# A change to a kernel

A Trainium2 kernel in raw Bass. Each change is traced through the code before it is run; then its result is given, and at the end why.

## The inputs

From the reference program:

~~~python
kernel_name = 'mk_xattn_seq_d2_seqx_r2_1d3305'
~~~

The reference program's inputs, by name, type and shape:

~~~text
x: float32 [16, 512, 512]
ctx_1024: float32 [16, 120, 512]
L0_xattn_W_q: float32 [512, 128]
L0_xattn_W_k: float32 [512, 128]
L0_xattn_W_v: float32 [512, 128]
L0_xattn_W_o: float32 [128, 512]
L0_xattn_w1: float32 [512, 512]
L0_xattn_b1: float32 [512]
L0_xattn_w2: float32 [512, 512]
L0_xattn_b2: float32 [512]
~~~

## The kernel

This version passes the check below. Parts that the changes do not touch are left out, as marked.

~~~python
import concourse.bass as bass
from concourse import mybir
from concourse.alu_op_type import AluOpType
from contextlib import ExitStack
BATCHES, QUERIES, DIM, KEYS = 16, 512, 512, 120
HEADS, HEAD_DIM = 8, 16
PART = 128
CHUNKS = DIM // PART
TILES = QUERIES // PART
PROJ = HEADS * HEAD_DIM
HALF = HEADS // 2
SCALE = HEAD_DIM ** -0.5
PAIRS = HEADS // 2
PAIR_ROWS = 2 * HEAD_DIM
HALVES = [slice(0, QUERIES // 2), slice(QUERIES // 2, QUERIES)]
SWAP_HEADS = [(r + HEAD_DIM) % PAIR_ROWS for r in range(PAIR_ROWS)]
STACK = 3 * PAIR_ROWS
STACK_MAX = STACK + HEADS
HEAD_ORDER = [0, 2, 4, 6, 1, 3, 5, 7]
def cross_attention_ffn_attention(nc, xT_d, ctx_d, ctxT_d, wq_d, wk_d, wv_d, wo_d, w1T_d, b1_d, w2T_d, b2_d,
                                  ident_d, pair_rows_d, max_rows_d, outT_d):
    fp32, fp32r = mybir.dt.float32, mybir.dt.float32r
    ACT, AX = mybir.ActivationFunctionType, mybir.AxisListType
    ADD, SUB, MULT = AluOpType.add, AluOpType.subtract, AluOpType.mult
    with ExitStack() as ctx:
        def sb(name, shape, dt=fp32):
            return ctx.enter_context(nc.sbuf_tensor(name, shape, dt))
        def bank(name):
            return ctx.enter_context(nc.psum_tensor(name, [PART, 512], fp32))
        def sem(name):
            return ctx.enter_context(nc.semaphore(name))
        def split(name, shape):
            return sb(name + "_hi", shape, fp32r), sb(name + "_lo", shape, fp32r)
# ... lines 34 to 44 left out
        pair_rows = sb("pair_rows", [PART, 2])
# ... lines 46 to 51 left out
        keys_hi, keys_lo = split("keys", [KEYS, DIM])
        k_parts = sb("k_parts", [STACK, PAIRS, KEYS], fp32r)
        k_stack = sb("k_stack", [PART, HEADS, KEYS], fp32r)
        v_ones = sb("v_ones", [KEYS, HEADS, PAIR_ROWS])
        q_stack = sb("q_stack", [PART, PAIRS, QUERIES], fp32r)
# ... lines 57 to 68 left out
        x2T = sb("x2T", [PART, CHUNKS, QUERIES])
# ... lines 70 to 74 left out
        late_probsT_hi, late_probsT_lo = split("late_probsT", [KEYS, QUERIES])
        outT = sb("outT", [PART, CHUNKS, QUERIES])
        w1T, w2T = x2T, outT
        late = [bank(f"late{i}") for i in range(2)]
        early = [bank(f"early{i}") for i in range(4)]
        evens = bank("evens")
        odds = bank("odds")
        masks_loaded = sem("masks_loaded")
        kv_weights_loaded = sem("kv_weights_loaded")
        wq_loaded = sem("wq_loaded")
        small_loaded = sem("small_loaded")
        ffn_loaded = sem("ffn_loaded")
        first_x_loaded = [sem(f"first_x_loaded{c}") for c in range(CHUNKS)]
        x_loaded = [sem(f"x_loaded{p}") for p in range(2)]
# ... lines 89 to 102 left out
        k_mm = sem("k_mm")
        v_mm = sem("v_mm")
        k_rounded = sem("k_rounded")
        k_split = sem("k_split")
        v_copied = sem("v_copied")
        k_built = sem("k_built")
        q_mm = sem("q_mm")
        q_rounded = sem("q_rounded")
        q_split = sem("q_split")
        q_stacked = sem("q_stacked")
# ... lines 113 to 118 left out
        pv_mm = sem("pv_mm")
# ... lines 120 to 129 left out
        x1_done = sem("x1_done")
# ... lines 131 to 147 left out
        out_mm = sem("out_mm")
        out_done = sem("out_done")
        block = ctx.enter_context(nc.Block())
        def run_steps(engine, step):
            step(-1, 1, has_late=False)
            step(0, 0, first=True)
            with engine.Fori(0, BATCHES // 2 - 2) as pair:
                step(pair, 1)
                step(pair + 1, 0)
            step(BATCHES // 2 - 2, 1)
            step(BATCHES // 2 - 1, 0, has_next=False)
            step(BATCHES // 2 - 1, 1, has_early=False)
        @block.sync
        def _(sp):
            def load_x(b, p):
                sp.dma_start(xT[p][:, :, :], xT_d[bass.ds(b, 1)].rearrange("o p c q -> p (o c) q")).then_inc(x_loaded[p], 16)
            def load_early_keysT(b):
                sp.dma_start(early_keysT[:, :, :], ctxT_d[bass.ds(b, 1)].rearrange("o p c k -> p (o c) k")).then_inc(early_keysT_loaded, 16)
            def load_late_keysT(b):
                sp.dma_start(late_keysT[:, :, :], ctxT_d[bass.ds(b, 1)].rearrange("o p c k -> p (o c) k")).then_inc(late_keysT_loaded, 16)
            def load_keys(b, p):
                sp.dma_start(keys[p][:, :], ctx_d[bass.ds(b, 1)].rearrange("o k d -> k (o d)")).then_inc(keys_loaded[p], 16)
            sp.dma_start(wk[:, :, :], wk_d).then_inc(kv_weights_loaded, 16)
            load_early_keysT(0)
            sp.dma_start(wv[:, :, :], wv_d).then_inc(kv_weights_loaded, 16)
            sp.dma_start(wq[:, :, :], wq_d).then_inc(wq_loaded, 16)
            for c in range(CHUNKS):
                sp.dma_start(xT[0][:, c, :], xT_d[0, :, c, :]).then_inc(first_x_loaded[c], 16)
            sp.dma_start(pair_rows[:, :], pair_rows_d).then_inc(masks_loaded, 16)
            sp.dma_start(max_rows[:, :], max_rows_d).then_inc(masks_loaded, 16)
            sp.dma_start(ident[:, :], ident_d).then_inc(small_loaded, 16)
            sp.dma_start(wo[:, :], wo_d).then_inc(small_loaded, 16)
            sp.dma_start(b1[:, :], b1_d).then_inc(small_loaded, 16)
            sp.dma_start(b2[:, :], b2_d).then_inc(small_loaded, 16)
            load_x(1, 1)
            sp.dma_start(w1T[:, :, :], w1T_d).then_inc(ffn_loaded, 16)
            sp.wait_ge(v_mm, 1)
            load_early_keysT(1)
            load_late_keysT(0)
            sp.dma_start(w2T[:, :, :], w2T_d).then_inc(ffn_loaded, 16)
            load_keys(0, 0)
            load_keys(1, 1)
            def step(pair, p, loads=True, last=False):
                b = 2 * pair + p
                if loads:
                    sp.wait_ge(v_mm, b + 2)
                    load_early_keysT(b + 2)
                    sp.wait_ge(x1_done, CHUNKS * b + CHUNKS)
                    load_x(b + 2, p)
                if not last:
                    sp.wait_ge(late_score_mm, b + 1)
                    load_late_keysT(b + 1)
                for c in range(CHUNKS):
                    sp.wait_ge(out_done, CHUNKS * b + c + 1)
                    sp.dma_start(outT_d[bass.ds(b, 1), :, c, :].rearrange("o p q -> p (o q)"), outT[:, c, :]).then_inc(out_stored, 16)
                if loads:
                    load_keys(b + 2, p)
            step(0, 0)
            with sp.Fori(0, BATCHES // 2 - 2) as pair:
                step(pair, 1)
                step(pair + 1, 0)
            step(BATCHES // 2 - 2, 1)
            step(BATCHES // 2 - 1, 0, loads=False)
            step(BATCHES // 2 - 1, 1, loads=False, last=True)
            sp.wait_ge(out_stored, 16 * CHUNKS * BATCHES)
        @block.gpsimd
        def _(pool):
            nc.gpsimd.memset(v_ones[:, :, :], 1.0).then_inc(ones_set, 1)
            pool.wait_ge(masks_loaded, 32)
            nc.gpsimd.tensor_copy(k_stack[:, :, :], max_rows[:, :].unsqueeze(2).to_broadcast([PART, HEADS, KEYS])).then_inc(pool_ready, 1)
            pool.wait_ge(pool_ready, 1)
            def split_x(n, p):
                pool.wait_ge(x_rounded, n)
                nc.gpsimd.tensor_tensor(xT_lo[:, :, :], xT[p][:, :, :], xT_hi[:, :, :].bitcast(fp32), SUB).then_inc(x_split, 1)
                pool.wait_ge(x_split, n + 1)
            def step(pair, p, has_late=True, has_early=True, first=False, has_next=True):
                b = 2 * pair + p
                a = b + 1
                if has_early:
                    pool.wait_ge(k_split, a + 1)
                    stack = k_stack[0:STACK, :, :].rearrange("r (pair odd) k -> r pair odd k", odd=2)
                    for odd in range(2):
                        rows = pair_rows[0:STACK, odd:odd + 1].unsqueeze(2).to_broadcast([STACK, PAIRS, KEYS])
                        nc.gpsimd.tensor_tensor(stack[:, :, odd, :], k_parts[:, :, :].bitcast(fp32), rows, MULT).then_inc(k_built, 1)
                        pool.wait_ge(k_built, 2 * a + odd + 1)
                if has_early and has_next:
                    split_x(a + 1, p)
                if not has_late:
                    pool.wait_ge(ffn_loaded, 32)
                    nc.gpsimd.tensor_copy(w2T_hi[:, :, :], w2T[:, :, :]).then_inc(w2_split, 1)
                    pool.wait_ge(w2_split, 1)
                    nc.gpsimd.tensor_tensor(w2T_lo[:, :, :], w2T[:, :, :], w2T_hi[:, :, :].bitcast(fp32), SUB).then_inc(w2_split, 1)
                    pool.wait_ge(w2_split, 2)
                if has_late:
                    pool.wait_ge(keys_rounded, b + 1)
                    nc.gpsimd.tensor_tensor(keys_lo[:, :], keys[p][:, :], keys_hi[:, :].bitcast(fp32), SUB).then_inc(keys_split, 1)
                    pool.wait_ge(keys_split, b + 1)
                if has_early:
                    for c in range(CHUNKS):
                        pool.wait_ge(x1_rounded, CHUNKS * a + c + 1)
                        nc.gpsimd.tensor_tensor(x1T_lo[:, c, :], x1T[:, c, :], x1T_hi[:, c, :].bitcast(fp32), SUB).then_inc(x1_split, 1)
                    pool.wait_ge(x1_split, CHUNKS * (a + 1))
            run_steps(pool, step)
        @block.scalar
        def _(act):
            act.wait_ge(ones_set, 1)
            act.wait_ge(masks_loaded, 32)
            def step(pair, p, has_late=True, has_early=True, first=False, has_next=True):
                b = 2 * pair + p
                a = b + 1
                def round_k():
                    act.wait_ge(k_mm, a + 1)
                    for pair_ in range(PAIRS):
                        last = nc.scalar.copy(k_parts[0:PAIR_ROWS, pair_, :], evens[PAIR_ROWS * pair_:PAIR_ROWS * (pair_ + 1), 0:KEYS])
                    last.then_inc(k_rounded, 1)
                def copy_v():
                    act.wait_ge(v_mm, a + 1)
                    if has_late:
                        act.wait_ge(pv_mm, 2 * a)
                    halves = early[0][0:KEYS, 0:PROJ].rearrange("k (pair odd d) -> k pair odd d", odd=2, d=HEAD_DIM)
                    pairs = v_ones[:, :, :].rearrange("k (pair odd) c -> k pair odd c", odd=2)
                    nc.scalar.copy(pairs[:, :, 0, 0:HEAD_DIM], halves[:, :, 0, :])
                    nc.scalar.copy(pairs[:, :, 1, HEAD_DIM:2 * HEAD_DIM], halves[:, :, 1, :]).then_inc(v_copied, 1)
                def round_q():
                    act.wait_ge(q_mm, a + 1)
                    for pair_ in range(PAIRS):
                        nc.scalar.copy(q_stack[0:PAIR_ROWS, pair_, :], odds[PAIR_ROWS * pair_:PAIR_ROWS * (pair_ + 1), :]).then_inc(q_rounded, 1)
                def relu(c):
                    act.wait_ge(up_mm, CHUNKS * b + c + 1)
                    if first and c == 0:
                        act.wait_ge(small_loaded, 16 * 4)
                    if c >= 2 or not first:
                        act.wait_ge(h_split, CHUNKS * b + c - 1)
                    nc.scalar.activation(hT[:, c % 2, :], late[c % 2][:, :], ACT.Relu, bias=b1[:, c:c + 1])
                    nc.scalar.activation(hT_hi[:, c, :], late[c % 2][:, :], ACT.Relu, bias=b1[:, c:c + 1]).then_inc(h_rounded, 1)
                def stack_maxima():
                    act.wait_ge(maxT_mm, a + 1)
                    for half in range(2):
                        nc.scalar.copy(q_stack[STACK:STACK_MAX, 2 * half:2 * half + 2, :],
                                       evens[STACK:STACK_MAX, :].unsqueeze(1).to_broadcast([HEADS, 2, QUERIES])).then_inc(max_stacked, 1)
                def exp(i):
                    act.wait_ge(score_mm, HEADS * a + i + 1)
                    nc.scalar.activation(probs[:, HEAD_ORDER[i], :], early[i % 4][0:KEYS, :], ACT.Exp, scale=SCALE).then_inc(exp_done, 1)
                def late_exps():
                    act.wait_ge(late_max_done, b + 1)
                    for t in range(TILES):
                        nc.scalar.activation(late_probs[:, t, :], late[0][:, t * KEYS:(t + 1) * KEYS], ACT.Exp,
                                             bias=late_neg_max[:, t:t + 1], accum_out=late_sum[:, t:t + 1]).then_inc(late_exp_done, 1)
                def round_late_probsT():
                    act.wait_ge(late_T_mm, b + 1)
                    nc.scalar.copy(late_probsT_hi[:, :], late[1][0:KEYS, :]).then_inc(late_T_rounded, 1)
                def part_evens():
                    act.wait_ge(pv_mm, 2 * a + 1)
                    nc.scalar.activation(even_sum[:, :], evens[:, :], ACT.Identity, scale=pair_rows[:, 1:2]).then_inc(even_sum_done, 1)
                    nc.scalar.activation(even_numer[:, :], evens[:, :], ACT.Identity, scale=pair_rows[:, 0:1]).then_inc(even_numer_done, 1)
                def round_attn(half):
                    act.wait_ge(attn_done, 2 * a + half + 1)
                    nc.scalar.copy(attnT_hi[:, HALVES[half]], attnT[:, HALVES[half]]).then_inc(attn_rounded, 1)
                def round_x1(c):
                    act.wait_ge(x1_done, CHUNKS * a + c + 1)
                    nc.scalar.copy(x1T_hi[:, c, :], x1T[:, c, :]).then_inc(x1_rounded, 1)
                if has_early and has_late:
                    round_q()
                if has_early:
                    round_k()
                    copy_v()
                if not has_late:
                    round_q()
                if has_late:
                    for c in range(CHUNKS):
                        relu(c)
                if has_early:
                    stack_maxima()
                    for i in range(HEADS):
                        exp(i)
                    part_evens()
                    round_attn(0)
                    round_attn(1)
                if has_late:
                    late_exps()
                if has_early:
                    round_x1(0)
                    round_x1(1)
                    round_x1(2)
                if has_late:
                    round_late_probsT()
                if has_early:
                    round_x1(3)
            run_steps(act, step)
        @block.vector
        def _(dve):
            nc.vector.memset(neg_max[:, :, :], 0.0).then_inc(dve_ready, 1)
            dve.wait_ge(dve_ready, 1)
            dve.wait_ge(wq_loaded, 16)
            nc.vector.tensor_copy(wq_hi[:, :, :], wq[:, :, :]).then_inc(wq_split, 1)
            dve.wait_ge(wq_split, 1)
            nc.vector.tensor_tensor(wq_lo[:, :, :], wq[:, :, :], wq_hi[:, :, :].bitcast(fp32), SUB).then_inc(wq_split, 1)
            for c in range(CHUNKS):
                dve.wait_ge(first_x_loaded[c], 16)
                nc.vector.tensor_copy(xT_hi[:, c, :], xT[0][:, c, :]).then_inc(first_x_rounded, 1)
                dve.wait_ge(first_x_rounded, c + 1)
                last = nc.vector.tensor_tensor(xT_lo[:, c, :], xT[0][:, c, :], xT_hi[:, c, :].bitcast(fp32), SUB)
            last.then_inc(x_split, 1)
            def split_wo():
                dve.wait_ge(small_loaded, 16 * 4)
                nc.vector.tensor_copy(wo_hi[:, :], wo[:, :]).then_inc(wo_split, 1)
                dve.wait_ge(wo_split, 1)
                nc.vector.tensor_tensor(wo_lo[:, :], wo[:, :], wo_hi[:, :].bitcast(fp32), SUB).then_inc(wo_split, 1)
            def step(pair, p, has_late=True, has_early=True, first=False, has_next=True):
                b = 2 * pair + p
                a = b + 1
                pa = 1 - p
                def split_k():
                    dve.wait_ge(k_rounded, a + 1)
                    for pair_ in range(PAIRS):
                        nc.vector.tensor_tensor(k_parts[2 * PAIR_ROWS:STACK, pair_, :], evens[PAIR_ROWS * pair_:PAIR_ROWS * (pair_ + 1), 0:KEYS],
                                                k_parts[0:PAIR_ROWS, pair_, :].bitcast(fp32), SUB)
                    nc.vector.tensor_copy(k_parts[PAIR_ROWS:2 * PAIR_ROWS, :, :].bitcast(fp32),
                                          k_parts[0:PAIR_ROWS, :, :].bitcast(fp32)).then_inc(k_split, 1)
                def split_q():
                    for pair_ in range(PAIRS):
                        dve.wait_ge(q_rounded, PAIRS * a + pair_ + 1)
                        last = nc.vector.tensor_tensor(q_stack[PAIR_ROWS:2 * PAIR_ROWS, pair_, :], odds[PAIR_ROWS * pair_:PAIR_ROWS * (pair_ + 1), :],
                                                       q_stack[0:PAIR_ROWS, pair_, :].bitcast(fp32), SUB)
                    last.then_inc(q_split, 1)
                def stack_q():
                    nc.vector.tensor_copy(q_stack[2 * PAIR_ROWS:STACK, :, :], q_stack[0:PAIR_ROWS, :, :].bitcast(fp32)).then_inc(q_stacked, 1)
                def round_x():
                    dve.wait_ge(x_loaded[p], 16 * (pair + 1 + p))
                    nc.vector.tensor_copy(xT_hi[:, :, :], xT[p][:, :, :]).then_inc(x_rounded, 1)
                def split_w1():
                    dve.wait_ge(ffn_loaded, 32)
                    nc.vector.tensor_copy(w1T_hi[:, :, :], w1T[:, :, :]).then_inc(w1_split, 1)
                    dve.wait_ge(w1_split, 1)
                    nc.vector.tensor_tensor(w1T_lo[:, :, :], w1T[:, :, :], w1T_hi[:, :, :].bitcast(fp32), SUB).then_inc(w1_split, 1)
                def round_keys():
                    dve.wait_ge(keys_loaded[p], 16 * (pair + 1))
                    nc.vector.tensor_copy(keys_hi[:, :], keys[p][:, :]).then_inc(keys_rounded, 1)
                def maxima(i):
                    t, half = i // 2, i % 2
                    dve.wait_ge(rank_mm, HEADS * a + i + 1)
                    scores = early[i % 4][:, 0:HALF * KEYS].rearrange("q (h k) -> q h k", k=KEYS)
                    at = STACK + HALF * half
                    nc.vector.reduce_max(neg_max[:, t, at:at + HALF], scores, AX.X, negate=True).then_inc(max_done, 1)
                def split_h(c):
                    dve.wait_ge(h_rounded, CHUNKS * b + c + 1)
                    nc.vector.tensor_tensor(hT_lo[:, c, :], hT[:, c % 2, :], hT_hi[:, c, :].bitcast(fp32), SUB).then_inc(h_split, 1)
                def x2(c):
                    dve.wait_ge(down_mm, CHUNKS * b + c + 1)
                    nc.vector.scalar_tensor_tensor(x2T[:, c, :], late[c % 2][:, :], b2[:, c:c + 1], x1T[:, c, :], ADD, ADD).then_inc(x2_done, 1)
                def late_maxima():
                    dve.wait_ge(late_score_mm, b + 1)
                    scores = late[0][:, 0:TILES * KEYS].rearrange("q (t k) -> q t k", k=KEYS)
                    nc.vector.reduce_max(late_neg_max[:, :], scores, AX.X, negate=True).then_inc(late_max_done, 1)
                def late_normalise():
                    dve.wait_ge(late_exp_done, TILES * (b + 1))
                    nc.vector.reciprocal(late_inv[:, :], late_sum[:, :]).then_inc(late_inv_done, 1)
                    dve.wait_ge(late_inv_done, b + 1)
                    nc.vector.tensor_tensor(late_norm[:, :, :], late_probs[:, :, :],
                                            late_inv[:, :].unsqueeze(2).to_broadcast([PART, TILES, KEYS]), MULT).then_inc(late_norm_done, 1)
                def split_late_probsT():
                    dve.wait_ge(late_T_rounded, b + 1)
                    nc.vector.tensor_tensor(late_probsT_lo[:, :], late[1][0:KEYS, :], late_probsT_hi[:, :].bitcast(fp32), SUB).then_inc(late_T_split, 1)
                def merge_heads():
                    dve.wait_ge(pv_mm, 2 * a + 2)
                    dve.wait_ge(even_sum_done, a + 1)
                    nc.vector.scalar_tensor_tensor(swapped_sum[:, :], odds[:, :], pair_rows[:, 0:1], even_sum[:, :], MULT, ADD).then_inc(sum_swapped, 1)
                    dve.wait_ge(even_numer_done, a + 1)
                    nc.vector.scalar_tensor_tensor(attnT[:, :], odds[:, :], pair_rows[:, 1:2], even_numer[:, :], MULT, ADD).then_inc(numer_done, 1)
                    dve.wait_ge(sum_swapped, a + 1)
                def invert(half):
                    if half == 0:
                        dve.wait_ge(sum_swapped, a + 1)
                    else:
                        dve.wait_ge(inv_swapped, 2 * a + 1)
                    nc.vector.reciprocal(swapped_sum[:, HALVES[half]], swapped_sum[:, HALVES[half]]).then_inc(inv_swapped, 1)
                def swap_inverses(half):
                    nc.vector.stream_shuffle(inv_sum[:, HALVES[half]], swapped_sum[:, HALVES[half]], SWAP_HEADS).then_inc(inv_done, 1)
                def divide(half):
                    if half == 0:
                        dve.wait_ge(numer_done, a + 1)
                        dve.wait_ge(inv_swapped, 2 * a + 2)
                    dve.wait_ge(inv_done, 2 * a + half + 1)
                    nc.vector.tensor_tensor(attnT[:, HALVES[half]], attnT[:, HALVES[half]], inv_sum[:, HALVES[half]], MULT).then_inc(attn_done, 1)
                def split_attn(half):
                    dve.wait_ge(attn_rounded, 2 * a + half + 1)
                    nc.vector.tensor_tensor(attnT_lo[:, HALVES[half]], attnT[:, HALVES[half]], attnT_hi[:, HALVES[half]].bitcast(fp32), SUB).then_inc(attn_split, 1)
                def out(c):
                    dve.wait_ge(out_mm, CHUNKS * b + c + 1)
                    if c == 0 and not first:
                        dve.wait_ge(out_stored, 16 * CHUNKS * b)
                    nc.vector.tensor_tensor(outT[:, c, :], late[c % 2][:, :], x2T[:, c, :], ADD).then_inc(out_done, 1)
                def x1(c):
                    dve.wait_ge(wo_mm, CHUNKS * a + c + 1)
                    nc.vector.tensor_tensor(x1T[:, c, :], early[c][:, :], xT[pa][:, c, :], ADD).then_inc(x1_done, 1)
                if has_early and has_late:
                    split_q()
                if has_early:
                    split_k()
                if not has_late:
                    split_q()
                if has_early:
                    stack_q()
                    for i in range(4):
                        maxima(i)
                if has_late:
                    split_h(0)
                    split_h(1)
                if has_early:
# ... lines 457 to 476 left out
                if has_early:
                    invert(1)
                    swap_inverses(0)
                    divide(0)
                    swap_inverses(1)
                    divide(1)
                    split_attn(0)
                    split_attn(1)
                if has_late:
                    late_maxima()
                if has_early:
                    x1(0)
                    x1(1)
                if has_late:
                    late_normalise()
                if has_early:
                    x1(2)
                    x1(3)
                if has_late:
                    split_late_probsT()
                    for c in range(CHUNKS):
                        out(c)
            run_steps(dve, step)
        @block.tensor
        def _(pe):
            def three_passes(out, pairs, first=True, last=True):
                for n, ((w_hi, w_lo), (m_hi, m_lo)) in enumerate(pairs):
                    nc.tensor.matmul(out, w_hi, m_hi, start=first and n == 0, stop=False)
                    nc.tensor.matmul(out, w_hi, m_lo, start=False, stop=False)
                    result = nc.tensor.matmul(out, w_lo, m_hi, start=False, stop=last and n == len(pairs) - 1)
                return result
            def project_q(n, chunks, first_batch=False):
                if 0 in chunks:
                    pe.wait_ge(x_split, n + 1)
                    if not first_batch:
                        pe.wait_ge(numer_done, n)
                result = three_passes(odds[:, :], [((wq_hi[:, c, :], wq_lo[:, c, :]), (xT_hi[:, c, :], xT_lo[:, c, :]))
                                                    for c in chunks], first=0 in chunks, last=CHUNKS - 1 in chunks)
                if CHUNKS - 1 in chunks:
                    result.then_inc(q_mm, 1)
            def project_k(n):
                pe.wait_ge(early_keysT_loaded, 16 * (n + 1))
                for c in range(CHUNKS):
                    last = nc.tensor.matmul(evens[:, 0:KEYS], wk[:, c, :], early_keysT[:, c, :], start=c == 0, stop=c == CHUNKS - 1)
                last.then_inc(k_mm, 1)
            def project_v():
                for c in range(CHUNKS):
                    last = nc.tensor.matmul(early[0][0:KEYS, 0:PROJ], early_keysT[:, c, :], wv[:, c, :],
                                            start=c == 0, stop=c == CHUNKS - 1)
                last.then_inc(v_mm, 1)
            pe.wait_ge(kv_weights_loaded, 32)
            project_k(0)
            project_v()
            pe.wait_ge(wq_split, 2)
            project_q(0, range(CHUNKS), first_batch=True)
            def step(pair, p, has_late=True, has_early=True, first=False, has_next=True):
                b = 2 * pair + p
                a = b + 1
                def rank(i):
                    t, half = i // 2, i % 2
                    if i == 0:
                        pe.wait_ge(k_built, 2 * a + 2)
                        pe.wait_ge(q_stacked, a + 1)
                        pe.wait_ge(v_copied, a + 1)
                    if i < 4 and has_late:
                        pe.wait_ge(x1_done, CHUNKS * a)
                    if i >= 4:
                        pe.wait_ge(max_done, HEADS * a + i - 3)
                    for n in range(2):
                        pair_ = 2 * half + n
                        last = nc.tensor.matmul(early[i % 4][:, 2 * KEYS * n:2 * KEYS * (n + 1)], q_stack[0:STACK, pair_, t * PART:(t + 1) * PART],
                                                k_stack[0:STACK, 2 * pair_:2 * pair_ + 2, :], start=True, stop=True)
                    last.then_inc(rank_mm, 1)
                def transpose_maxima():
                    if not has_late:
                        pe.wait_ge(small_loaded, 16 * 4)
                    pe.wait_ge(max_done, HEADS * (a + 1))
                    for t in range(TILES):
                        last = nc.tensor.transpose(evens[0:STACK_MAX, t * PART:(t + 1) * PART], neg_max[:, t, :], ident[:, :])
                    last.then_inc(maxT_mm, 1)
                def score(i):
                    h = HEAD_ORDER[i]
                    if i < 4:
                        pe.wait_ge(max_stacked, 2 * a + 1 + i // 2)
                    else:
                        pe.wait_ge(exp_done, HEADS * a + i - 3)
                    nc.tensor.matmul(early[i % 4][0:KEYS, :], k_stack[0:STACK_MAX, h, :], q_stack[0:STACK_MAX, h // 2, :],
                                     start=True, stop=True).then_inc(score_mm, 1)
                def weigh_values(odd):
                    for j in range(PAIRS):
                        pe.wait_ge(exp_done, HEADS * a + HALF * odd + j + 1)
                        h, tile = 2 * j + odd, slice(PAIR_ROWS * j, PAIR_ROWS * (j + 1))
                        last = nc.tensor.matmul((odds if odd else evens)[tile, :], v_ones[:, h, :], probs[:, h, :],
                                                start=True, stop=True, tile_position=(0, PAIR_ROWS * j))
                    last.then_inc(pv_mm, 1)
                def project_out(c):
                    if c == 0:
                        pe.wait_ge(attn_split, 2 * a + 2)
                        if not has_late:
                            pe.wait_ge(wo_split, 2)
                    cols = slice(c * PART, (c + 1) * PART)
                    three_passes(early[c][:, :], [((wo_hi[:, cols], wo_lo[:, cols]), (attnT_hi[:, :], attnT_lo[:, :]))]).then_inc(wo_mm, 1)
                def up(f):
                    if first and f == 0:
                        pe.wait_ge(w1_split, 2)
                    if f < 2 and not first:
                        pe.wait_ge(out_done, CHUNKS * b + f - 1)
                    if f >= 2:
                        pe.wait_ge(h_rounded, CHUNKS * b + f - 1)
                    cols = slice(f * PART, (f + 1) * PART)
                    for c in range(CHUNKS):
                        if f == 0:
                            pe.wait_ge(x1_split, CHUNKS * b + c + 1)
                        result = three_passes(late[f % 2][:, :], [((w1T_hi[:, c, cols], w1T_lo[:, c, cols]), (x1T_hi[:, c, :], x1T_lo[:, c, :]))],
                                              first=c == 0, last=c == CHUNKS - 1)
                    result.then_inc(up_mm, 1)
                def down(d):
                    if first and d == 0:
                        pe.wait_ge(w2_split, 2)
                    if d == 1:
                        pe.wait_ge(h_rounded, CHUNKS * (b + 1))
                    if d >= 2:
                        pe.wait_ge(x2_done, CHUNKS * b + d - 1)
                    cols = slice(d * PART, (d + 1) * PART)
                    for c in range(CHUNKS):
                        if d == 0:
                            pe.wait_ge(h_split, CHUNKS * b + max(c, 2) + 1)
                        result = three_passes(late[d % 2][:, :], [((w2T_hi[:, c, cols], w2T_lo[:, c, cols]), (hT_hi[:, c, :], hT_lo[:, c, :]))],
                                              first=c == 0, last=c == CHUNKS - 1)
                    result.then_inc(down_mm, 1)
                def late_scores():
                    pe.wait_ge(late_keysT_loaded, 16 * (b + 1))
                    for c in range(CHUNKS):
                        pe.wait_ge(x2_done, CHUNKS * b + max(c, 2) + 1)
                        for t in range(TILES):
                            last = nc.tensor.matmul(late[0][:, t * KEYS:(t + 1) * KEYS], x2T[:, c, t * PART:(t + 1) * PART],
                                                    late_keysT[:, c, :], start=c == 0 and t == 0, stop=c == CHUNKS - 1,
                                                    skip_group_check=True)
                    last.then_inc(late_score_mm, 1)
                def late_transpose():
                    pe.wait_ge(late_norm_done, b + 1)
                    for t in range(TILES):
                        last = nc.tensor.transpose(late[1][0:KEYS, t * PART:(t + 1) * PART], late_norm[:, t, :], ident[:, :])
                    last.then_inc(late_T_mm, 1)
                def output(c):
                    if c == 0:
                        pe.wait_ge(late_T_split, b + 1)
                        pe.wait_ge(keys_split, b + 1)
                    if c >= 2:
                        pe.wait_ge(out_done, CHUNKS * b + c - 1)
                    cols = slice(c * PART, (c + 1) * PART)
                    three_passes(late[c % 2][:, :], [((keys_hi[:, cols], keys_lo[:, cols]), (late_probsT_hi[:, :], late_probsT_lo[:, :]))]).then_inc(out_mm, 1)
                if has_late:
                    up(0)
                    up(1)
                if has_early:
                    for i in range(4):
                        rank(i)
# ... lines 635 to 656 left out
                    weigh_values(0)
                    weigh_values(1)
                if has_late:
                    down(3)
                    late_scores()
                if has_early and has_next:
                    project_q(a + 1, range(2))
                    pe.wait_ge(even_numer_done, a + 1)
                    project_k(a + 1)
                if has_early:
                    for c in range(CHUNKS):
                        project_out(c)
                if has_late:
                    late_transpose()
                if has_early and has_next:
                    project_q(a + 1, range(2, 3))
                    pe.wait_ge(x1_done, CHUNKS * a + 1)
                    project_v()
                if has_late:
                    output(0)
                    output(1)
                if has_early and has_next:
                    project_q(a + 1, range(3, 4))
                if has_late:
                    output(2)
                    output(3)
            run_steps(pe, step)
def kernel(x, ctx_1024, L0_xattn_W_q, L0_xattn_W_k, L0_xattn_W_v, L0_xattn_W_o,
           L0_xattn_w1, L0_xattn_b1, L0_xattn_w2, L0_xattn_b2):
    import numpy as np
    import concourse.bacc as bacc
    from concourse.bass_utils import run_bass_kernel_spmd
    def by_partition(w):
        w = np.asarray(w)
        return w.reshape(CHUNKS, PART, w.shape[1]).transpose(1, 0, 2)
    x, ctx = np.asarray(x), np.asarray(ctx_1024)
    row, head = np.arange(PART)[:, None], np.arange(HEADS)[None, :]
    inputs = {
        "xT": x.reshape(BATCHES, QUERIES, CHUNKS, PART).transpose(0, 3, 2, 1),
        "ctx": ctx,
        "ctxT": ctx.reshape(BATCHES, KEYS, CHUNKS, PART).transpose(0, 3, 2, 1),
        "wq": by_partition(L0_xattn_W_q),
        "wk": by_partition(L0_xattn_W_k),
        "wv": by_partition(L0_xattn_W_v),
        "wo": np.asarray(L0_xattn_W_o),
        "w1T": by_partition(np.asarray(L0_xattn_w1).T),
        "b1": np.asarray(L0_xattn_b1).reshape(CHUNKS, PART).T,
        "w2T": by_partition(np.asarray(L0_xattn_w2).T),
        "b2": np.asarray(L0_xattn_b2).reshape(CHUNKS, PART).T,
        "ident": np.eye(PART, dtype=np.float32),
        "pair_rows": (row // HEAD_DIM % 2 == head[:, :2]).astype(np.float32),
        "max_rows": (row == STACK + head).astype(np.float32),
    }
    inputs = {name + "_dram": np.ascontiguousarray(a) for name, a in inputs.items()}
    nc = bacc.Bacc("TRN2", target_bir_lowering=False, num_devices=1)
    args = [nc.dram_tensor(name, a.shape, mybir.dt.from_np(a.dtype), kind="ExternalInput").ap()
            for name, a in inputs.items()]
    outT = nc.dram_tensor("outT_dram", (BATCHES, PART, CHUNKS, QUERIES), mybir.dt.float32, kind="ExternalOutput").ap()
    cross_attention_ffn_attention(nc, *args, outT)
    result = run_bass_kernel_spmd(nc, [inputs], core_ids=[0]).results[0]["outT_dram"]
    return np.ascontiguousarray(result.transpose(0, 3, 2, 1)).reshape(BATCHES, QUERIES, DIM)
~~~

## The check

Each version is built for the chip and then run in the instruction-level simulator with its race detector on. The run must end, and the outputs must be finite and agree with the reference within bounds. A version can fail by a data race, a semaphore race, a deadlock, NaN or inf, wrong values, a read of memory that it has not written, or a refusal by the build. The simulator fills memory that was never written with NaN and refuses most reads of bytes that still belong to an earlier tile.

## Change 1, to the kernel above

~~~diff
--- before.py
+++ after.py
@@ -79,6 +79,7 @@
         early = [bank(f"early{i}") for i in range(4)]
         evens = bank("evens")
         odds = bank("odds")
+        out_banks = [late[0], late[1], early[2], early[3]]
         masks_loaded = sem("masks_loaded")
         kv_weights_loaded = sem("kv_weights_loaded")
         wq_loaded = sem("wq_loaded")
@@ -216,6 +217,14 @@
             pool.wait_ge(masks_loaded, 32)
             nc.gpsimd.tensor_copy(k_stack[:, :, :], max_rows[:, :].unsqueeze(2).to_broadcast([PART, HEADS, KEYS])).then_inc(pool_ready, 1)
             pool.wait_ge(pool_ready, 1)
+            def build_k(n):
+                pool.wait_ge(k_split, n + 1)
+                stack = k_stack[0:STACK, :, :].rearrange("r (pair odd) k -> r pair odd k", odd=2)
+                for odd in range(2):
+                    rows = pair_rows[0:STACK, odd:odd + 1].unsqueeze(2).to_broadcast([STACK, PAIRS, KEYS])
+                    nc.gpsimd.tensor_tensor(stack[:, :, odd, :], k_parts[:, :, :].bitcast(fp32), rows, MULT).then_inc(k_built, 1)
+                    pool.wait_ge(k_built, 2 * n + odd + 1)
+            build_k(0)
             def split_x(n, p):
                 pool.wait_ge(x_rounded, n)
                 nc.gpsimd.tensor_tensor(xT_lo[:, :, :], xT[p][:, :, :], xT_hi[:, :, :].bitcast(fp32), SUB).then_inc(x_split, 1)
@@ -223,13 +232,6 @@
             def step(pair, p, has_late=True, has_early=True, first=False, has_next=True):
                 b = 2 * pair + p
                 a = b + 1
-                if has_early:
-                    pool.wait_ge(k_split, a + 1)
-                    stack = k_stack[0:STACK, :, :].rearrange("r (pair odd) k -> r pair odd k", odd=2)
-                    for odd in range(2):
-                        rows = pair_rows[0:STACK, odd:odd + 1].unsqueeze(2).to_broadcast([STACK, PAIRS, KEYS])
-                        nc.gpsimd.tensor_tensor(stack[:, :, odd, :], k_parts[:, :, :].bitcast(fp32), rows, MULT).then_inc(k_built, 1)
-                        pool.wait_ge(k_built, 2 * a + odd + 1)
                 if has_early and has_next:
                     split_x(a + 1, p)
                 if not has_late:
@@ -247,31 +249,40 @@
                         pool.wait_ge(x1_rounded, CHUNKS * a + c + 1)
                         nc.gpsimd.tensor_tensor(x1T_lo[:, c, :], x1T[:, c, :], x1T_hi[:, c, :].bitcast(fp32), SUB).then_inc(x1_split, 1)
                     pool.wait_ge(x1_split, CHUNKS * (a + 1))
+                if has_early and has_next:
+                    build_k(a + 1)
             run_steps(pool, step)
         @block.scalar
         def _(act):
             act.wait_ge(ones_set, 1)
             act.wait_ge(masks_loaded, 32)
+            def round_k(n):
+                act.wait_ge(k_mm, n + 1)
+                for pair_ in range(PAIRS):
+                    last = nc.scalar.copy(k_parts[0:PAIR_ROWS, pair_, :], evens[PAIR_ROWS * pair_:PAIR_ROWS * (pair_ + 1), 0:KEYS])
+                last.then_inc(k_rounded, 1)
+            def copy_v(n, first_batch=False):
+                act.wait_ge(v_mm, n + 1)
+                if not first_batch:
+                    act.wait_ge(pv_mm, 2 * n)
+                halves = early[0][0:KEYS, 0:PROJ].rearrange("k (pair odd d) -> k pair odd d", odd=2, d=HEAD_DIM)
+                pairs = v_ones[:, :, :].rearrange("k (pair odd) c -> k pair odd c", odd=2)
+                nc.scalar.copy(pairs[:, :, 0, 0:HEAD_DIM], halves[:, :, 0, :])
+                nc.scalar.copy(pairs[:, :, 1, HEAD_DIM:2 * HEAD_DIM], halves[:, :, 1, :]).then_inc(v_copied, 1)
+            def stack_q(n):
+                act.wait_ge(q_mm, n + 1)
+                for half in range(2):
+                    for pair_ in range(2 * half, 2 * half + 2):
+                        nc.scalar.copy(q_stack[0:PAIR_ROWS, pair_, :], odds[PAIR_ROWS * pair_:PAIR_ROWS * (pair_ + 1), :]).then_inc(q_rounded, 1)
+                    for pair_ in range(2 * half, 2 * half + 2):
+                        last = nc.scalar.copy(q_stack[2 * PAIR_ROWS:STACK, pair_, :], odds[PAIR_ROWS * pair_:PAIR_ROWS * (pair_ + 1), :])
+                    last.then_inc(q_stacked, 1)
+            round_k(0)
+            copy_v(0, first_batch=True)
+            stack_q(0)
             def step(pair, p, has_late=True, has_early=True, first=False, has_next=True):
                 b = 2 * pair + p
                 a = b + 1
-                def round_k():
-                    act.wait_ge(k_mm, a + 1)
-                    for pair_ in range(PAIRS):
-                        last = nc.scalar.copy(k_parts[0:PAIR_ROWS, pair_, :], evens[PAIR_ROWS * pair_:PAIR_ROWS * (pair_ + 1), 0:KEYS])
-                    last.then_inc(k_rounded, 1)
-                def copy_v():
-                    act.wait_ge(v_mm, a + 1)
-                    if has_late:
-                        act.wait_ge(pv_mm, 2 * a)
-                    halves = early[0][0:KEYS, 0:PROJ].rearrange("k (pair odd d) -> k pair odd d", odd=2, d=HEAD_DIM)
-                    pairs = v_ones[:, :, :].rearrange("k (pair odd) c -> k pair odd c", odd=2)
-                    nc.scalar.copy(pairs[:, :, 0, 0:HEAD_DIM], halves[:, :, 0, :])
-                    nc.scalar.copy(pairs[:, :, 1, HEAD_DIM:2 * HEAD_DIM], halves[:, :, 1, :]).then_inc(v_copied, 1)
-                def round_q():
-                    act.wait_ge(q_mm, a + 1)
-                    for pair_ in range(PAIRS):
-                        nc.scalar.copy(q_stack[0:PAIR_ROWS, pair_, :], odds[PAIR_ROWS * pair_:PAIR_ROWS * (pair_ + 1), :]).then_inc(q_rounded, 1)
                 def relu(c):
                     act.wait_ge(up_mm, CHUNKS * b + c + 1)
                     if first and c == 0:
@@ -306,13 +317,6 @@
                 def round_x1(c):
                     act.wait_ge(x1_done, CHUNKS * a + c + 1)
                     nc.scalar.copy(x1T_hi[:, c, :], x1T[:, c, :]).then_inc(x1_rounded, 1)
-                if has_early and has_late:
-                    round_q()
-                if has_early:
-                    round_k()
-                    copy_v()
-                if not has_late:
-                    round_q()
                 if has_late:
                     for c in range(CHUNKS):
                         relu(c)
@@ -325,6 +329,8 @@
                     round_attn(1)
                 if has_late:
                     late_exps()
+                if has_early and has_next:
+                    round_k(a + 1)
                 if has_early:
                     round_x1(0)
                     round_x1(1)
@@ -333,6 +339,9 @@
                     round_late_probsT()
                 if has_early:
                     round_x1(3)
+                if has_early and has_next:
+                    copy_v(a + 1)
+                    stack_q(a + 1)
             run_steps(act, step)
         @block.vector
         def _(dve):
@@ -353,25 +362,24 @@
                 nc.vector.tensor_copy(wo_hi[:, :], wo[:, :]).then_inc(wo_split, 1)
                 dve.wait_ge(wo_split, 1)
                 nc.vector.tensor_tensor(wo_lo[:, :], wo[:, :], wo_hi[:, :].bitcast(fp32), SUB).then_inc(wo_split, 1)
+            def split_k(n):
+                dve.wait_ge(k_rounded, n + 1)
+                for pair_ in range(PAIRS):
+                    nc.vector.tensor_tensor(k_parts[2 * PAIR_ROWS:STACK, pair_, :], evens[PAIR_ROWS * pair_:PAIR_ROWS * (pair_ + 1), 0:KEYS],
+                                            k_parts[0:PAIR_ROWS, pair_, :].bitcast(fp32), SUB)
+                nc.vector.tensor_copy(k_parts[PAIR_ROWS:2 * PAIR_ROWS, :, :].bitcast(fp32),
+                                      k_parts[0:PAIR_ROWS, :, :].bitcast(fp32)).then_inc(k_split, 1)
+            def split_q(n):
+                for pair_ in range(PAIRS):
+                    dve.wait_ge(q_rounded, PAIRS * n + pair_ + 1)
+                    nc.vector.tensor_tensor(q_stack[PAIR_ROWS:2 * PAIR_ROWS, pair_, :], odds[PAIR_ROWS * pair_:PAIR_ROWS * (pair_ + 1), :],
+                                            q_stack[0:PAIR_ROWS, pair_, :].bitcast(fp32), SUB).then_inc(q_split, 1)
+            split_k(0)
+            split_q(0)
             def step(pair, p, has_late=True, has_early=True, first=False, has_next=True):
                 b = 2 * pair + p
                 a = b + 1
                 pa = 1 - p
-                def split_k():
-                    dve.wait_ge(k_rounded, a + 1)
-                    for pair_ in range(PAIRS):
-                        nc.vector.tensor_tensor(k_parts[2 * PAIR_ROWS:STACK, pair_, :], evens[PAIR_ROWS * pair_:PAIR_ROWS * (pair_ + 1), 0:KEYS],
-                                                k_parts[0:PAIR_ROWS, pair_, :].bitcast(fp32), SUB)
-                    nc.vector.tensor_copy(k_parts[PAIR_ROWS:2 * PAIR_ROWS, :, :].bitcast(fp32),
-                                          k_parts[0:PAIR_ROWS, :, :].bitcast(fp32)).then_inc(k_split, 1)
-                def split_q():
-                    for pair_ in range(PAIRS):
-                        dve.wait_ge(q_rounded, PAIRS * a + pair_ + 1)
-                        last = nc.vector.tensor_tensor(q_stack[PAIR_ROWS:2 * PAIR_ROWS, pair_, :], odds[PAIR_ROWS * pair_:PAIR_ROWS * (pair_ + 1), :],
-                                                       q_stack[0:PAIR_ROWS, pair_, :].bitcast(fp32), SUB)
-                    last.then_inc(q_split, 1)
-                def stack_q():
-                    nc.vector.tensor_copy(q_stack[2 * PAIR_ROWS:STACK, :, :], q_stack[0:PAIR_ROWS, :, :].bitcast(fp32)).then_inc(q_stacked, 1)
                 def round_x():
                     dve.wait_ge(x_loaded[p], 16 * (pair + 1 + p))
                     nc.vector.tensor_copy(xT_hi[:, :, :], xT[p][:, :, :]).then_inc(x_rounded, 1)
@@ -384,7 +392,7 @@
                     dve.wait_ge(keys_loaded[p], 16 * (pair + 1))
                     nc.vector.tensor_copy(keys_hi[:, :], keys[p][:, :]).then_inc(keys_rounded, 1)
                 def maxima(i):
-                    t, half = i // 2, i % 2
+                    t, half = i % TILES, i // TILES
                     dve.wait_ge(rank_mm, HEADS * a + i + 1)
                     scores = early[i % 4][:, 0:HALF * KEYS].rearrange("q (h k) -> q h k", k=KEYS)
                     at = STACK + HALF * half
@@ -436,18 +444,11 @@
                     dve.wait_ge(out_mm, CHUNKS * b + c + 1)
                     if c == 0 and not first:
                         dve.wait_ge(out_stored, 16 * CHUNKS * b)
-                    nc.vector.tensor_tensor(outT[:, c, :], late[c % 2][:, :], x2T[:, c, :], ADD).then_inc(out_done, 1)
+                    nc.vector.tensor_tensor(outT[:, c, :], out_banks[c][:, :], x2T[:, c, :], ADD).then_inc(out_done, 1)
                 def x1(c):
                     dve.wait_ge(wo_mm, CHUNKS * a + c + 1)
                     nc.vector.tensor_tensor(x1T[:, c, :], early[c][:, :], xT[pa][:, c, :], ADD).then_inc(x1_done, 1)
-                if has_early and has_late:
-                    split_q()
-                if has_early:
-                    split_k()
-                if not has_late:
-                    split_q()
-                if has_early:
-                    stack_q()
+                if has_early:
                     for i in range(4):
                         maxima(i)
                 if has_late:
@@ -480,11 +481,11 @@
                     divide(0)
                     swap_inverses(1)
                     divide(1)
+                if has_late:
+                    late_maxima()
+                if has_early:
                     split_attn(0)
                     split_attn(1)
-                if has_late:
-                    late_maxima()
-                if has_early:
                     x1(0)
                     x1(1)
                 if has_late:
@@ -494,8 +495,13 @@
                     x1(3)
                 if has_late:
                     split_late_probsT()
+                if has_early and has_next:
+                    split_k(a + 1)
+                if has_late:
                     for c in range(CHUNKS):
                         out(c)
+                if has_early and has_next:
+                    split_q(a + 1)
             run_steps(dve, step)
         @block.tensor
         def _(pe):
@@ -533,13 +539,17 @@
                 b = 2 * pair + p
                 a = b + 1
                 def rank(i):
-                    t, half = i // 2, i % 2
+                    t, half = i % TILES, i // TILES
                     if i == 0:
                         pe.wait_ge(k_built, 2 * a + 2)
-                        pe.wait_ge(q_stacked, a + 1)
                         pe.wait_ge(v_copied, a + 1)
-                    if i < 4 and has_late:
+                    if t == 0:
+                        pe.wait_ge(q_stacked, 2 * a + half + 1)
+                        pe.wait_ge(q_split, PAIRS * a + 2 * half + 2)
+                    if i == 1 and has_late:
                         pe.wait_ge(x1_done, CHUNKS * a)
+                    if i == 2 and has_late and not first:
+                        pe.wait_ge(out_done, CHUNKS * b)
                     if i >= 4:
                         pe.wait_ge(max_done, HEADS * a + i - 3)
                     for n in range(2):
@@ -580,7 +590,7 @@
                     if first and f == 0:
                         pe.wait_ge(w1_split, 2)
                     if f < 2 and not first:
-                        pe.wait_ge(out_done, CHUNKS * b + f - 1)
+                        pe.wait_ge(out_done, CHUNKS * (b - 1) + f + 1)
                     if f >= 2:
                         pe.wait_ge(h_rounded, CHUNKS * b + f - 1)
                     cols = slice(f * PART, (f + 1) * PART)
@@ -622,10 +632,10 @@
                     if c == 0:
                         pe.wait_ge(late_T_split, b + 1)
                         pe.wait_ge(keys_split, b + 1)
-                    if c >= 2:
-                        pe.wait_ge(out_done, CHUNKS * b + c - 1)
+                    if c >= 2 and has_early:
+                        pe.wait_ge(x1_done, CHUNKS * a + c + 1)
                     cols = slice(c * PART, (c + 1) * PART)
-                    three_passes(late[c % 2][:, :], [((keys_hi[:, cols], keys_lo[:, cols]), (late_probsT_hi[:, :], late_probsT_lo[:, :]))]).then_inc(out_mm, 1)
+                    three_passes(out_banks[c][:, :], [((keys_hi[:, cols], keys_lo[:, cols]), (late_probsT_hi[:, :], late_probsT_lo[:, :]))]).then_inc(out_mm, 1)
                 if has_late:
                     up(0)
                     up(1)
@@ -660,7 +670,7 @@
                     down(3)
                     late_scores()
                 if has_early and has_next:
-                    project_q(a + 1, range(2))
+                    project_q(a + 1, range(3))
                     pe.wait_ge(even_numer_done, a + 1)
                     project_k(a + 1)
                 if has_early:
@@ -669,17 +679,12 @@
                 if has_late:
                     late_transpose()
                 if has_early and has_next:
-                    project_q(a + 1, range(2, 3))
                     pe.wait_ge(x1_done, CHUNKS * a + 1)
                     project_v()
-                if has_late:
-                    output(0)
-                    output(1)
-                if has_early and has_next:
                     project_q(a + 1, range(3, 4))
                 if has_late:
-                    output(2)
-                    output(3)
+                    for c in range(CHUNKS):
+                        output(c)
             run_steps(pe, step)
 def kernel(x, ctx_1024, L0_xattn_W_q, L0_xattn_W_k, L0_xattn_W_v, L0_xattn_W_o,
            L0_xattn_w1, L0_xattn_b1, L0_xattn_w2, L0_xattn_b2):
~~~

### Trace

1. The hunks in order.
 - `out_banks` aliases late[0], late[1], early[2], early[3].
 - Pool: `build_k(n)` is hoisted; `build_k(0)` runs up front and `build_k(a + 1)` at the end of a step (k_stack, k_parts, k_split, k_built).
 - ACT: `round_k`, `copy_v` and the new `stack_q` take n. Batch 0 runs up front, a+1 late in a step. `stack_q` reads each odds quadrant twice and writes q_stack rows 0:32 and 64:96; q_stacked rises by 2 per batch.
 - DVE: `split_k` and `split_q` take n; q_split rises by 4 per batch; the DVE copy `stack_q` is gone. `maxima` uses `i % TILES, i // TILES`. `out` reads `out_banks[c]`. `late_maxima` precedes `split_attn`.
 - PE: `rank` has new order and waits; `up` and `output` have new waits; `project_q` takes chunks 0-2 early and chunk 3 after `project_v`; the outputs run together.

2. Batch counts. `step(-1, 1, has_late=False)` has a=0, so the prologue serves n=0 and this step prepares n=1. Step b=0 prepares n=2. Step b=14 has a=15 and `has_next=False`, so it prepares nothing. Every producer and consumer covers n=0..15. k_built reaches 2n+2; rank at a waits `2 * a + 2`. Counts agree.

3. q_stack. For batch a, ACT makes q_stacked 2a+1 after pairs 0 and 1, 2a+2 after pairs 2 and 3. DVE makes q_split 4a+1 to 4a+4. rank i=0 (half 0, pairs 0,1) waits 2a+1 and 4a+2; i=4 (half 1, pairs 2,3) waits 2a+2 and 4a+4. At a=0: 1 and 2, then 2 and 4. Rows 0:32 precede both through q_rounded. Rows 64:96 now hold the rounded odds value, the same value as a copy of rows 0:32. The fp32r output in SBUF from a PSUM read is a form ACT already uses, and partition start 64 is a quadrant start.

4. Overwriting q_stack for a+1: could a score of batch a still read it? ACT passed `score_mm >= HEADS * a + 8` in exp(7) before `stack_q(a + 1)`, and MATMULs complete in program order. DVE writes rows 32:64 only after ACT's q_rounded. Ordered.

5. K path. `project_k(a + 1)` writes evens after `even_numer_done`. ACT `round_k(a + 1)` overwrites k_parts rows 0:32; the last reader is Pool's build_k(a), and PE waited k_built 2a+2 in rank(0) before it could raise k_mm to a+2. DVE follows k_rounded. Pool's build_k(a+1) overwrites k_stack after k_split a+2, which follows k_mm and therefore all scores of batch a. The next evens write is `transpose_maxima`, behind rank(0)'s k_built wait and so behind split_k's reads. Closed.

6. V path. `copy_v(a + 1)` waits v_mm a+2 and pv_mm 2(a+1), the count after step a's two `weigh_values`. For n=0 the pv wait is dropped and ones_set covers the memset. early[0] is rewritten by rank(0) only after v_copied; project_v overwrites it after x1_done 4a+1, the read of early[0] by x1(0).

7. odds. `project_q(a + 1, range(3))` starts after numer_done a+1, and both merge reads of odds precede that increment. The three-chunk and one-chunk calls keep `first` on chunk 0 and `last` on chunk 3; project_k and project_v between them are in other banks. For the later `weigh_values(1)`, the reads by ACT and DVE lie behind rank(4)'s waits for q_stacked and q_split.

8. Output banks. output(2) into early[2] waits x1_done 4a+3, output(3) waits 4a+4: x1 has read each bank. Next step rank(2) waits `out_done >= CHUNKS * b`, i.e. all four outs of b-1; at b=1 that is 4. rank(3) follows. rank(1) waits x1_done 4a for early[1]. The first late step has no earlier out. On the last step (b=15, no early part) output(2) has no own wait; output(0) waited late_T_split 16, and DVE, a strict FIFO, did the outs of batch 14 before that instruction. Closed there as well.

9. late banks. up(0) waits 4(b-1)+1, up(1) 4(b-1)+2: for b=1 that is 1 and 2, the reads of late[0] and late[1]. output(0) and output(1) follow late_T_split, behind the exps of late[0] and the split's read of late[1]. down uses follow h_rounded and x2_done as before.

10. Rank order. At i both `rank` and `maxima` use t=i%4, half=i//4, so scores land in early[i%4] and max in column 96+4*half of tile t. i>=4 waits max_done 8a+i-3, freeing that bank. The transpose waits all 8. The middle maxima calls lie in lines left out, unchanged by the diff.

11. Deadlock. In step a PE needs, in order and among others: numer_done and x_split, even_numer_done, attn_split, late_norm_done, x1_done 4a+1, late_T_split, x1_done. DVE's late_maxima needs late_score_mm, which PE raises before project_q and project_out, so moving it ahead of split_attn makes no cycle. ACT's round_k(a+1) needs k_mm, raised before project_out, so it does not block round_x1. DVE's split_k comes after split_late_probsT and needs ACT's earlier round_k. out(c) needs output(c), which needs no split_q. copy_v and stack_q end the ACT step, their sources issued before the outputs. Pool's build_k(a+1) follows the x1 splits, all available. No cycle in the printed lines. In the prologue DVE splits q and k after its xT_lo work, ahead of round_x, so xT_hi is not overwritten before project_q(0) has ended.

12. The double read of odds. ACT copies quadrants 0 and 1, then reads quadrants 0 and 1 again for rows 64:96. DVE starts on quadrant 0 once q_rounded reaches 4n+1, and nothing orders that read against ACT's second read of quadrant 0. In the earlier code ACT had moved on to another quadrant. No byte is written by either read, so there is no stale value or byte race. On silicon the Trainium skill's PSUM page states that a ScalarE read and a VectorE read of one bank and quadrant at the same time do collide. This stays a real hazard; whether the simulator's detector counts two reads does not follow from the printed lines. The SBUF writes (0:32, 64:96 by ACT, 32:64 by DVE) are disjoint.

13. Weighing. All write/read pairs, counts and the last trips close. The riskiest new write is output(2) into early[2], closed by `pe.wait_ge(x1_done, CHUNKS * a + c + 1)` and rank's `pe.wait_ge(out_done, CHUNKS * b)`. The one open item is the read against read on odds, which would be reported as a bank conflict if counted. The forecast is a pass, with that reservation.

Verdict before the run: it passes the check (chance of passing: 62 in 100).

### Result

The version failed with a data race.

~~~text
PsumBankConflict: PSUM bank conflict (core 0): DVE READ(odds) and the earlier Activation READ(odds) both use PSUM bank 7, partitions 0-31, and nothing orders them: the earlier instruction is Activation instruction #9 and engine DVE is only synchronized with Activation instructions through #7.
Prior Instruction I-456 : ACT TensorCopy out=[dt.float32r@q_stack_set+131072:[[2048, 32], [1, 512]]] in=[dt.float32@odds_set:[[512, 32], [1, 512]]] 
Current Instruction I-1047 : DVE TensorTensor wait:S[q_rounded]>=1 out=[dt.float32r@q_stack_set+65536:[[2048, 32], [1, 512]]] in=[dt.float32@odds_set:[[512, 32], [1, 512]], dt.float32@q_stack_set:[[2048, 32], [1, 512]]] op=AluOpType.subtract  update:S[q_split]++1
~~~

## Trying a fix

Step 12 found this. For batch 0, Activation #7 and #8 are the two `q_rounded` copies and #9 is the second read of quadrant 0. `S[q_rounded]>=1` covers only #7, so `split_q` has to wait for the half's `q_stacked`, which follows the second reads.

~~~diff
--- before.py
+++ after.py
@@ -373,4 +373,5 @@
                 for pair_ in range(PAIRS):
                     dve.wait_ge(q_rounded, PAIRS * n + pair_ + 1)
+                    dve.wait_ge(q_stacked, 2 * n + pair_ // 2 + 1)
                     nc.vector.tensor_tensor(q_stack[PAIR_ROWS:2 * PAIR_ROWS, pair_, :], odds[PAIR_ROWS * pair_:PAIR_ROWS * (pair_ + 1), :],
                                             q_stack[0:PAIR_ROWS, pair_, :].bitcast(fp32), SUB).then_inc(q_split, 1)
~~~

`q_stacked` reaches 2n+1 after both reads of quadrants 0 and 1, and 2n+2 after those of 2 and 3, so ACT has left each quadrant before DVE enters it. ACT's `stack_q` waits only for `q_mm`, never for this split, so no cycle arises. `rank` keeps its counts. A second fault hidden behind this early stop, perhaps in the left-out lines, is the remaining risk; the other printed bank hand-overs look ordered, so a pass is likely. Chance of passing: 87 in 100.

The patched version passed the check.

The run confirms that waiting for `q_stacked` before each subtraction removes the conflict, and that no second fault stops this check. It is a cure, not run on a chip. DVE's subtraction of a half's first pair now also waits for the second pair's copy into rows 64:96, which is slightly more than its quadrant needs; the second pair's `q_rounded` copy stands before the needed read anyway. The kept `q_rounded` wait has become redundant, because ACT raises `q_stacked` later. The printed code shows no other place to mend.

## Why change 1 failed

The rule goes by PSUM bank and 32-partition quadrant, two reads included. The Trainium skill's PSUM page measures it for a ScalarE read against a VectorE read: a collision error, and mostly wrong data for the readers. On a chip the fault shows when the two reads overlap. Before the change ACT read each quadrant of `odds` once, in the copy that raised `q_rounded`, and rows 64:96 were filled by DVE from SBUF.

The trace in hindsight. Step 12 found the exact pair: "nothing orders that read against ACT's second read of quadrant 0". It left open whether two reads count, after "No byte is written by either read, so there is no stale value or byte race". That holds for written bytes but does not clear the pair. The printed check does not name bank conflicts, yet the PSUM page that the step leans on gave reason to expect a failure. Step 13 kept the finding as a reservation and forecast a pass, although the order is already missing in the prologue, in `stack_q(0)` against `split_q(0)`.

Step 7 considered `odds` only for PE writes against reads, never for ACT against DVE. The counts of 2 per batch on `q_stacked` and 4 on `q_split` in step 3, and the `out_done` waits in steps 8 and 9, hold against the printed lines. The patched version leaves them unchanged.

To carry over. When a copy that read SBUF is changed to read PSUM on another engine, check each read against every other engine's accesses to the same bank and quadrant, reads included: an increment on an earlier read does not cover a second read issued after it.
